# A change to a kernel

A Trainium2 kernel in Tile. Each change is traced through the code before it is run; then its result is given, and at the end why.

## The inputs

From the reference program:

~~~python
kernel_name = 'mk_gnn_resnorm_d1_gnn_r8_f15b8b'
def setup_inputs(seed: int=0):
    np.random.seed(seed)
    _w = jnp.asarray
    def _rec_inputs():
        import jax
        import jax.numpy as jnp
        _gk = jax.random.key(seed)
        x = -0.0002117 + 1 * jax.random.normal(jax.random.fold_in(_gk, 1), (6250, 256), jnp.float32)
        src = jax.random.randint(jax.random.fold_in(_gk, 2), (100000,), 0, 6250, jnp.int32)
        dst = jnp.minimum((6250 * jax.random.uniform(jax.random.fold_in(_gk, 3), (100000,)) ** 2.0).astype(jnp.int32), 49999)
        _o = jnp.argsort(dst, stable=True)
        src = src[_o]
        dst = dst[_o]
        return (x, src, dst)
    x, src, dst = _rec_inputs()
    def _L0_gnn_setup():
        import jax, jax.numpy as jnp
        import numpy as np
        N_NODES = 12500
        N_EDGES = 200000
        NFEAT, NHID, NCLASS = (256, 512, 256)
        def _init_params(key):
            ks = jax.random.split(key, 8)
            s = 0.02
            p = {'W1a': jax.random.normal(ks[0], (NFEAT, NHID), jnp.float32) * s, 'b1a': jnp.zeros((NHID,), jnp.float32), 'W1b': jax.random.normal(ks[1], (NHID, NHID), jnp.float32) * s, 'b1b': jnp.zeros((NHID,), jnp.float32), 'W2a': jax.random.normal(ks[2], (NHID, NHID), jnp.float32) * s, 'b2a': jnp.zeros((NHID,), jnp.float32), 'W2b': jax.random.normal(ks[3], (NHID, NCLASS), jnp.float32) * s, 'b2b': jnp.zeros((NCLASS,), jnp.float32), 'eps1': jnp.zeros((), jnp.float32), 'eps2': jnp.zeros((), jnp.float32)}
            return p
        def _gin_agg(h, src, dst, eps, n_nodes):
            agg = jax.ops.segment_sum(h[src], dst, num_segments=n_nodes)
            return (1.0 + eps) * h + agg
        key = jax.random.key(seed)
        kx, ke, kp = jax.random.split(key, 3)
        x = jax.random.normal(kx, (N_NODES, NFEAT), jnp.float32)
        edge_index = jax.random.randint(ke, (2, N_EDGES), 0, N_NODES, jnp.int64)
        inp = {'x': x, 'edge_index': edge_index}
        inp.update(_init_params(kp))
        return inp
    _L0_gnn_all = _L0_gnn_setup()
    _L0_gnn_in = {k: v for k, v in _L0_gnn_all.items() if k in ('W1a', 'b1a', 'W1b', 'b1b', 'W2a', 'b2a', 'W2b', 'b2b', 'eps1', 'eps2')}
    del _L0_gnn_all
    return {'x': x, 'src': src, 'dst': dst, 'L0_gnn_W1a': _L0_gnn_in['W1a'], 'L0_gnn_b1a': _L0_gnn_in['b1a'], 'L0_gnn_W1b': _L0_gnn_in['W1b'], 'L0_gnn_b1b': _L0_gnn_in['b1b'], 'L0_gnn_W2a': _L0_gnn_in['W2a'], 'L0_gnn_b2a': _L0_gnn_in['b2a'], 'L0_gnn_W2b': _L0_gnn_in['W2b'], 'L0_gnn_b2b': _L0_gnn_in['b2b'], 'L0_gnn_eps1': _L0_gnn_in['eps1'], 'L0_gnn_eps2': _L0_gnn_in['eps2']}
~~~

## The kernel

This version passes the check below. Parts that the changes do not touch are left out, as marked.

~~~python
import math
from contextlib import ExitStack
import concourse.bass as bass
import concourse.tile as tile
from concourse import mybir
from concourse.masks import make_identity
from concourse._compat import with_exitstack
F32 = mybir.dt.float32
I32 = mybir.dt.int32
AF = mybir.ActivationFunctionType
ALU = mybir.AluOpType
AX = mybir.AxisListType
P = 128
EPS_LN = 1e-5
GRP = 6
AHEAD = 20
HEAVY = 4
W = 10
RANGE = 4
PACE = 1.1
TILES = 4
SIGMAS = 6.5
NACC = 4
GGRP = 4
GAHEAD = 6
BLK = 512
def deviation(e, E):
    return SIGMAS * math.sqrt(max(e, 1) * max(1.0 - e / E, 0.0)) + 24
def counted(N, E):
    def node(e):
        return N * min((e + deviation(e, E)) / E, 1.0) ** 2
    def span(e, n):
        per = E * E / (2.0 * N * e)
        root = (SIGMAS + math.sqrt(SIGMAS * SIGMAS + 4 * n)) / 2
        return root * root / per + 2
    total = pairs = 0
    while node((total + GRP) * P) < HEAVY * P and span((total + GRP) * P, P) <= W:
        total += GRP
    while pairs + 2 <= total and span((pairs + 2) * P, 2 * P) <= W:
        pairs += 2
    return total, pairs
def places(N, E):
    step = GRP * P
    groups = -(-E // step)
    def node(e, side):
        return N * min(max((e + side * deviation(e, E)) / E, 0.0), 1.0) ** 2
    lo = [int(node(step * g, -1)) // P for g in range(groups)]
    hi = [min(int(node(step * g, 1)), N - 1) // P + 1 for g in range(groups)]
    return lo, hi
@with_exitstack
def tile_gin_residual_layernorm(
    ctx: ExitStack,
    tc: tile.TileContext,
    x: bass.AP,
# ... lines 55 to 67 left out
):
    nc = tc.nc
    N, D = x.shape
    E = src.shape[0]
    H = w1a.shape[1]
    KD, KH = D // P, H // P
    NT = -(-N // P)
    NCH = -(-E // P)
    lo, hi = places(N, E)
    NG = len(lo)
    NC, NC2 = counted(N, E)
    G0 = NC // GRP
    NCP = NG * GRP
    KM = max(h - l for l, h in zip(lo, hi)) + 1
    PAD = N
    ROWS = -(-(N + 1 + P) // P) * P
    const = ctx.enter_context(tc.tile_pool(name="const", bufs=1))
    dram = ctx.enter_context(tc.tile_pool(name="dram", bufs=1, space=bass.MemoryType.DRAM))
    h1 = dram.tile([N, H], F32, name="h1")
    srcs = const.tile([P, NCP], I32, name="srcs")
    dsti = const.tile([P, NCP], I32, name="dsti")
    dstf = const.tile([P, NCP], F32, name="dstf")
    slot = const.tile([P, NCP], F32, name="slot")
    nc.gpsimd.memset(srcs, 0)
    nc.gpsimd.memset(dsti, 0)
    ident = const.tile([P, P], F32, name="ident")
    make_identity(nc, ident)
    iota = const.tile([P, P], F32, name="iota")
    nc.gpsimd.iota(iota, pattern=[[1, P]], base=0, channel_multiplier=0,
                   allow_small_or_imprecise_dtypes=True)
    part = const.tile([P, 1], F32, name="part")
    nc.gpsimd.iota(part, pattern=[[0, 1]], base=0, channel_multiplier=1,
                   allow_small_or_imprecise_dtypes=True)
    first = const.tile([P, P], F32, name="first")
    nc.vector.memset(first, 0.0)
    nc.vector.memset(first[0:1, :], 1.0)
    ones = const.tile([P, 1], F32, name="ones")
    nc.vector.memset(ones, 1.0)
    lowest = const.tile([P, NG], F32, name="lowest")
    highest = const.tile([P, NG], F32, name="highest")
# ... lines 108 to 115 left out
    mask = const.tile([P, KM, NG], F32, name="mask")
    flag = const.tile([1, 1], I32, name="flag")
    near = const.tile([P, NC], F32, name="near")
    start = const.tile([1, NC], I32, name="start")
    with tc.tile_pool(name="prep", bufs=2) as prep, tc.tile_pool(
        name="prepp", bufs=2, space=bass.MemoryType.PSUM
    ) as prepp:
        full = E // P
        rest = E - full * P
        for a, to in ((dst, dsti), (src, srcs)):
            for c0 in range(0, NCH, P):
                m = min(P, NCH - c0)
                raw = prep.tile([P, P], I32, tag="raw", name="raw", bufs=4)
# ... lines 129 to 142 left out
                rawf = prep.tile([P, P], F32, tag="rawf", name="rawf", bufs=4)
                nc.vector.tensor_copy(rawf[:m], raw[:m])
                tp = prepp.tile([P, P], F32, tag="tp", name="tp")
# ... lines 146 to 148 left out
        sloti = prep.tile([P, NCP], I32, tag="sloti", name="sloti", bufs=1)
# ... lines 150 to 155 left out
        bp = prepp.tile([P, NG], F32, tag="bp", name="bp", bufs=1)
# ... lines 157 to 159 left out
        base = prep.tile([P, NG], F32, tag="base", name="base", bufs=1)
        nc.vector.tensor_copy(base, bp)
        basei = prep.tile([P, NG], I32, tag="basei", name="basei", bufs=1)
        nc.vector.tensor_copy(basei, base)
        tb = prep.tile([P, NG], I32, tag="tb", name="tb", bufs=1)
        nc.vector.tensor_scalar(tb, basei, 7, None, op0=ALU.arith_shift_right)
        wb = prep.tile([P, NG], I32, tag="wb", name="wb", bufs=1)
        nc.vector.tensor_scalar(wb, basei, P - 1, None, op0=ALU.bitwise_and)
        own = prep.tile([P, NG], F32, tag="own", name="own", bufs=1)
        nc.vector.scalar_tensor_tensor(own, wb, part, tb, op0=ALU.is_gt, op1=ALU.add)
# ... lines 170 to 172 left out
        diff = prep.tile([P, NG, GRP], F32, tag="diff", name="diff", bufs=1)
# ... lines 174 to 182 left out
        bad = prep.tile([P, 7], F32, tag="bad", name="bad", bufs=1)
        worst = prep.tile([P, 7], F32, tag="worst", name="worst", bufs=1)
        nc.vector.tensor_reduce(worst[:, 0:1], flat, axis=AX.X, op=ALU.max)
        nc.vector.tensor_reduce(worst[:, 1:2], flat, axis=AX.X, op=ALU.min)
        room = prep.tile([P, 2, NG], F32, tag="room", name="room", bufs=1)
# ... lines 188 to 192 left out
        cp = prepp.tile([P, NC], F32, tag="cp", name="cp", bufs=1)
# ... lines 194 to 206 left out
        nc.vector.tensor_reduce(worst[:, 6:7], dstf[:, :NC], axis=AX.X, op=ALU.max)
        nc.vector.tensor_scalar(bad[:, 4:5], worst[:, 4:5], float(W - 1), None, op0=ALU.is_gt)
        nc.vector.tensor_scalar(bad[:, 5:6], worst[:, 5:6], 0.0, None, op0=ALU.is_lt)
        nc.vector.tensor_scalar(
            bad[:, 6:7], worst[:, 6:7], float(HEAVY * P - 1), None, op0=ALU.is_gt
        )
        fp = prepp.tile([1, 7], F32, tag="fp", name="fp", bufs=1)
        nc.tensor.matmul(fp, ones, bad, start=True, stop=True)
        fsum = prep.tile([1, 1], F32, tag="fsum", name="fsum", bufs=1)
        nc.vector.tensor_reduce(fsum, fp, axis=AX.X, op=ALU.add)
        nc.vector.tensor_copy(flag, fsum)
    e1 = const.tile([P, 2], F32, name="e1")
    nc.scalar.dma_start(e1[:, 0:1], eps1.partition_broadcast(P))
    nc.scalar.dma_start(e1[:, 1:2], eps2.partition_broadcast(P))
    nc.vector.tensor_scalar(e1, e1, 1.0, None, op0=ALU.add)
    def weight(w, kk, width, name):
        t = const.tile([P, kk, width], F32, name=name)
        nc.scalar.dma_start(t, w.rearrange("(k p) f -> p k f", p=P))
        return t
    w1a_s = weight(w1a, KD, H, "w1a_s")
    w1b_s = weight(w1b, KH, H, "w1b_s")
    w2a_s = weight(w2a, KH, H, "w2a_s")
    w2b_s = weight(w2b, KH, D, "w2b_s")
    b1a_s = const.tile([P, KH], F32, name="b1a_s")
    b2a_s = const.tile([P, KH], F32, name="b2a_s")
    with nc.allow_non_contiguous_dma(reason="biases, one value per partition"):
        nc.scalar.dma_start(b1a_s, b1a.rearrange("(k p) -> p k", p=P))
        nc.scalar.dma_start(b2a_s, b2a.rearrange("(k p) -> p k", p=P))
    b1b_s = const.tile([P, H], F32, name="b1b_s")
    b2b_s = const.tile([P, D], F32, name="b2b_s")
    nc.scalar.dma_start(b1b_s, b1b.partition_broadcast(P))
    nc.scalar.dma_start(b2b_s, b2b.partition_broadcast(P))
    lneps = const.tile([P, 1], F32, name="lneps")
    nc.vector.memset(lneps, EPS_LN)
    def rows(t):
        return min(P, N - t * P)
    def norm(pool, y, m, r):
        st = pool.tile([P, 6], F32, tag="st", name="st", bufs=3)
        nc.vector.bn_stats(st[:m], y[:m])
        mv = pool.tile([P, 2], F32, tag="mv", name="mv", bufs=3)
        nc.vector.bn_aggr(mv[:m], st[:m])
        sd = pool.tile([P, 1], F32, tag="sd", name="sd", bufs=3)
        nc.scalar.activation(sd[:m], mv[:m, 1:2], AF.Sqrt, bias=lneps[:m])
        rs = pool.tile([P, 1], F32, tag="rs", name="rs", bufs=3)
        nc.vector.reciprocal(rs[:m], sd[:m])
        o = pool.tile([P, D], F32, tag="o", name="o", bufs=3)
        nc.vector.tensor_scalar(
            o[:m], y[:m], mv[:m, 0:1], rs[:m], op0=ALU.subtract, op1=ALU.mult
        )
        nc.sync.dma_start(out[r : r + m, :], o[:m])
    def ordered(ctx):
        psum = ctx.enter_context(tc.tile_pool(name="psum", bufs=2, space=bass.MemoryType.PSUM))
        odram = ctx.enter_context(
            tc.tile_pool(name="odram", bufs=1, space=bass.MemoryType.DRAM)
        )
        ctx.enter_context(tc.manual_schedule())
        iop = psum.tile([P, P], F32, tag="iop", name="iop", bufs=1)
        nc.vector.tensor_copy(iop, iota)
        order = list(range(G0, NG))
        chunks = [c for g in order for c in range(g * GRP, min((g + 1) * GRP, NCH))]
        NGC = len(chunks)
        place = {c: i for i, c in enumerate(chunks)}
        first_use, last_use = {}, {}
        for k, g in enumerate(order):
            for t in range(lo[g], min(hi[g], NT - 1) + 1):
                first_use.setdefault(t, k)
                last_use[t] = k
        heavy = list(range(HEAVY))
        apart = [t for t in heavy if t not in last_use]
        ts = sorted(last_use, key=last_use.get)
        tail = [t for t in ts if last_use[t] == len(order) - 1]
        ts = [t for t in ts if t not in tail]
        blocks = [sorted(apart)] if apart else []
        blocks += [sorted(ts[i : i + TILES]) for i in range(0, len(ts), TILES)]
        blocks.append(sorted(tail))
        ranges = [range(k, min(k + RANGE, NT)) for k in range(0, NT, RANGE)]
        counts = odram.tile([len(ranges), HEAVY, P, RANGE * P], F32, name="counts")
        def layer(number, ctx, table, width, scale, wa, ba, wb, wide, finish):
            kk = width // P
            edge = ctx.enter_context(tc.tile_pool(name=f"edge{number}", bufs=3))
            dense = ctx.enter_context(tc.tile_pool(name=f"dense{number}", bufs=2))
            acc = {}
            gathered = {}
            sels = {}
            left = {t: (len(ranges) if t < HEAVY else 0) for t in range(NT)}
            def seed(t):
                m = rows(t)
                a = edge.tile([P, width], F32, tag="acc", name="acc", bufs=16)
                if m < P:
                    nc.vector.memset(a, 0.0)
                nc.sync.dma_start(a[:m], table[t * P : t * P + m, :])
                nc.scalar.activation(a[:m], a[:m], AF.Copy, scale=scale[:m])
                acc[t] = a
            def gather(i):
                if i >= NGC:
                    return
                c = chunks[i]
                g = edge.tile([P, width], F32, tag="g", name="g", bufs=AHEAD + 2)
                nc.gpsimd.indirect_dma_start(
                    out=g, out_offset=None, in_=table,
                    in_offset=bass.IndirectOffsetOnAxis(ap=srcs[:, c : c + 1], axis=0),
                )
                gathered[c] = g
            def select(g):
                c0 = g * GRP
                n = min(GRP, NCH - c0)
                sel = edge.tile([P, GRP, P], F32, tag="sel", name="sel", bufs=4)
                nc.vector.tensor_tensor(
                    sel[:, :n, :], iop.unsqueeze(1).to_broadcast([P, n, P]),
                    slot[:, c0 : c0 + n].unsqueeze(2).to_broadcast([P, n, P]), op=ALU.is_equal,
                )
                sels[g] = sel
            def block(ts):
                nb = sum(rows(t) for t in ts)
                zt = dense.tile([P, kk, TILES * P], F32, tag="zt", name="zt")
                for i, t in enumerate(ts):
                    m = rows(t)
                    pt = psum.tile([P, kk, P], F32, tag="mm", name="pt", bufs=4)
                    a = acc.pop(t)
                    for k in range(kk):
                        nc.tensor.transpose(
                            pt[:, k, :m], a[:m, k * P : (k + 1) * P], ident[:m, :m]
                        )
                    nc.scalar.copy(zt[:, :, i * P : i * P + m], pt[:, :, :m])
                    yield 0.11 * kk
                ht = dense.tile([P, KH, TILES * P], F32, tag="ht", name="ht")
                for f in range(KH):
                    ph = psum.tile([P, TILES * P], F32, tag="mm", name="ph", bufs=4)
                    for k in range(kk):
                        nc.tensor.matmul(
                            ph[:, :nb], wa[:, k, f * P : (f + 1) * P], zt[:, k, :nb],
                            start=(k == 0), stop=(k == kk - 1),
                        )
                    nc.scalar.activation(ht[:, f, :nb], ph[:, :nb], AF.Relu, bias=ba[:, f : f + 1])
                    yield 0.00167 * kk * nb
                for i, t in enumerate(ts):
                    m = rows(t)
                    po = psum.tile([P, wide], F32, tag="mm", name="po", bufs=4)
                    for f in range(KH):
                        nc.tensor.matmul(
                            po[:m], ht[:, f, i * P : i * P + m], wb[:, f, :],
                            start=(f == 0), stop=(f == KH - 1),
                        )
                    finish(dense, t, m, po)
                    yield 0.00167 * KH * wide
            def products(table_of):
                for r, ks in enumerate(ranges):
                    n = len(ks)
                    xr = dense.tile([P, RANGE, width], F32, tag="xr", name="xr")
                    whole = min(n, N // P - ks[0])
                    if whole:
                        nc.sync.dma_start(
                            xr[:, :whole, :],
                            table[ks[0] * P : (ks[0] + whole) * P, :].rearrange(
                                "(k p) d -> p k d", p=P
                            ),
                        )
                    if whole < n:
                        k = ks[-1]
                        nc.sync.dma_start(xr[: rows(k), whole, :], table[k * P : N, :])
                    for t in heavy:
                        cf = dense.tile([P, RANGE, P], F32, tag="cf", name="cf", bufs=3)
                        table_of(cf, r, ks, t)
                        pm = psum.tile([P, width], F32, tag="pm", name="pm", bufs=3)
                        for i, k in enumerate(ks):
                            m = rows(k)
                            nc.tensor.matmul(
                                pm, cf[:m, i, :], xr[:m, i, :], start=(i == 0), stop=(i == n - 1)
                            )
                        nc.vector.tensor_tensor(acc[t], pm, acc[t], op=ALU.add)
                        left[t] -= 1
                        yield 0.00167 * n * width
            def load_counts(cf, r, ks, t):
                nc.sync.dma_start(
                    cf[:, : len(ks), :].rearrange("p k j -> p (k j)"),
                    counts[r, t, :, : len(ks) * P],
                )
            def counting():
                room = HEAVY * P + W
                at = edge.tile([P, NT, room], mybir.dt.uint16, tag="at", name="at", bufs=1)
                for k in range(0, NT, 7):
                    nc.vector.memset(at[:, k : k + 7, :], 0)
                    yield 1.0
                F16 = mybir.dt.float16
                wide = edge.tile([P, NT * W], F16, tag="wide", name="wide", bufs=1)
                nc.gpsimd.iota(wide, pattern=[[1, NT * W]], base=0, channel_multiplier=0,
                               allow_small_or_imprecise_dtypes=True)
                si = edge.tile([P, NC], I32, tag="si", name="si", bufs=2)
                nc.vector.tensor_scalar(si, srcs[:, :NC], P - 1, None, op0=ALU.bitwise_and)
                low = edge.tile([P, NC], F32, tag="low", name="low", bufs=1)
                nc.vector.tensor_copy(low, si)
                si = edge.tile([P, NC], I32, tag="si", name="si", bufs=2)
                nc.vector.tensor_scalar(si, srcs[:, :NC], 7, None, op0=ALU.arith_shift_right)
                place = edge.tile([P, NC], F32, tag="place", name="place", bufs=1)
                nc.vector.tensor_copy(place, si)
                nc.vector.scalar_tensor_tensor(
                    place, place, float(W), near, op0=ALU.mult, op1=ALU.add
                )
                yield 3.0
                todo = [(c, 2) for c in range(0, NC2, 2)] + [(c, 1) for c in range(NC2, NC)]
                ready = []
                sums = []
                def make(c, n):
                    pair = []
                    for i in range(c, c + n):
                        a = edge.tile([P, P], F16, tag="ca", name="ca", bufs=6)
                        nc.vector.tensor_scalar(
                            a, wide[:, :P], low[:, i : i + 1], None, op0=ALU.is_equal
                        )
                        b = edge.tile([P, NT * W], F16, tag="cb", name="cb", bufs=6)
                        nc.vector.tensor_scalar(
                            b, wide, place[:, i : i + 1], None, op0=ALU.is_equal
                        )
                        pair.append((a, b))
                    ready.append((c, pair))
                def add():
                    c, pc = sums.pop(0)
                    v = nc.values_load(
                        start[0:1, c : c + 1], engines=[mybir.EngineType.DVE],
                        min_val=0, max_val=HEAVY * P - 1,
                        skip_runtime_bounds_check_because="this path is taken only if destinations"
                        " of counted edges lie below HEAVY * P",
                    )
                    to = at[:, :, bass.ds(v, W)]
                    nc.vector.tensor_tensor(
                        to, pc.rearrange("p (k w) -> p k w", w=W), to, op=ALU.add
                    )
                make(*todo.pop(0))
                while ready:
                    if todo:
                        make(*todo.pop(0))
                    c, pair = ready.pop(0)
                    pc = psum.tile([P, NT * W], F32, tag="mm", name="pc", bufs=4)
                    for i, (a, b) in enumerate(pair):
                        nc.tensor.matmul(pc, a, b, start=(i == 0), stop=(i == len(pair) - 1))
                    if sums:
                        add()
                    sums.append((c, pc))
                    yield 0.5 * len(pair)
                add()
                def convert(cf, r, ks, t):
                    n = len(ks)
                    nc.scalar.copy(
                        cf[:, :n, :], at[:, ks[0] : ks[0] + n, t * P : (t + 1) * P]
                    )
                    nc.sync.dma_start(
                        counts[r, t, :, : n * P], cf[:, :n, :].rearrange("p k j -> p (k j)")
                    )
                yield from products(convert)
            todo = []
            credit = 0.0
            def pump(amount):
                nonlocal credit
                credit = min(credit + amount, 2.5)
                while todo and credit > 0:
                    try:
                        credit -= next(todo[0])
                    except StopIteration:
                        todo.pop(0)
            unseeded = sorted((t for t in first_use if t >= HEAVY), key=first_use.get)
            waiting = list(blocks)
            for i in range(min(AHEAD, NGC)):
                gather(i)
            for t in heavy:
                seed(t)
            select(order[0])
            select(order[1])
            work = 0.00167 * N * (kk + wide / P) * KH + 0.11 * kk * NT + 0.00167 * HEAVY * NT * width
            if number == 1:
                work += 3.0 + 0.5 * NC
            rate = PACE * work / NGC
            aside = counting() if number == 1 else products(load_counts)
            todo.append(aside)
            for k, g in enumerate(order):
                while unseeded and first_use[unseeded[0]] <= k + 3:
                    seed(unseeded.pop(0))
                if k + 2 < len(order):
                    select(order[k + 2])
                c0 = g * GRP
                cs = range(c0, min(c0 + GRP, NCH))
                pm = psum.tile([P, width], F32, tag="pm", name="pm", bufs=3)
                sel = sels.pop(g)
                for i, c in enumerate(cs):
                    gather(place[c] + AHEAD)
                    nc.tensor.matmul(
                        pm, sel[:, c - c0, :], gathered.pop(c),
                        start=(i == 0), stop=(i == len(cs) - 1),
                    )
                    if i < len(cs) - 1:
                        pump(rate)
                for t in range(lo[g], min(hi[g], NT - 1) + 1):
                    nc.vector.scalar_tensor_tensor(
                        acc[t], pm, mask[:, t - lo[g], g : g + 1], acc[t],
                        op0=ALU.mult, op1=ALU.add,
                    )
                for b in list(waiting):
                    if all(last_use.get(t, -1) <= k and not left[t] for t in b):
                        todo.insert(len(todo) - (aside in todo), block(b))
                        waiting.remove(b)
                pump(rate)
            while todo or waiting:
                pump(1.0)
                for b in list(waiting):
                    if not any(left[t] for t in b):
                        todo.append(block(b))
                        waiting.remove(b)
        def finish1(dense, t, m, po):
            y = dense.tile([P, H], F32, tag="h1t", name="h1t")
            nc.vector.tensor_tensor(y[:m], po[:m], b1b_s[:m], op=ALU.add)
            h = dense.tile([P, H], F32, tag="h1r", name="h1r", bufs=3)
            nc.scalar.activation(h[:m], y[:m], AF.Relu)
            nc.scalar.dma_start(h1[t * P : t * P + m, :], h[:m])
        def finish2(dense, t, m, po):
            r = dense.tile([P, D], F32, tag="r", name="r", bufs=3)
            nc.sync.dma_start(r[:m], x[t * P : t * P + m, :])
            y = dense.tile([P, D], F32, tag="y", name="y", bufs=3)
            nc.vector.tensor_tensor(y[:m], po[:m], b2b_s[:m], op=ALU.add)
            nc.vector.tensor_tensor(y[:m], y[:m], r[:m], op=ALU.add)
            norm(dense, y, m, t * P)
        with ExitStack() as inner:
            layer(1, inner, x, D, e1[:, 0:1], w1a_s, b1a_s, w1b_s, H, finish1)
        with ExitStack() as inner:
            layer(2, inner, h1[:, :], H, e1[:, 1:2], w2a_s, b2a_s, w2b_s, D, finish2)
    def general(ctx):
        gdram = ctx.enter_context(
            tc.tile_pool(name="gdram", bufs=1, space=bass.MemoryType.DRAM)
        )
        edge = ctx.enter_context(tc.tile_pool(name="gedge", bufs=3))
        dense = ctx.enter_context(tc.tile_pool(name="gdense", bufs=2))
        psum = ctx.enter_context(tc.tile_pool(name="gpsum", bufs=2, space=bass.MemoryType.PSUM))
        acc1 = [gdram.tile([ROWS, D], F32, name=f"acc1_{k}") for k in range(NACC)]
        acc2 = [gdram.tile([ROWS, H], F32, name=f"acc2_{k}") for k in range(NACC)]
        before = edge.tile([P, P], F32, name="before", bufs=1)
# ... lines 540 to 544 left out
        spare = edge.tile([P, 1], F32, name="spare", bufs=1)
        nc.vector.tensor_scalar(spare, part, float(N + 1), None, op0=ALU.add)
        to = edge.tile([P, NCP], F32, name="to", bufs=1)
        nc.vector.tensor_scalar(to, dstf, float(PAD), None, op0=ALU.min)
        nc.gpsimd.affine_select(
            out=to[:, full:], in_=to[:, full:], pattern=[[-P, NCP - full]],
            compare_op=ALU.is_ge, fill=float(PAD), base=E - 1 - full * P, channel_multiplier=-1,
        )
        move = edge.tile([P, NCP], F32, name="move", bufs=1)
        nc.vector.tensor_scalar(move, to, -1.0, spare, op0=ALU.mult, op1=ALU.add)
        add_to = edge.tile([P, NCP], I32, name="add_to", bufs=1)
        zeros = edge.tile([P, 1600], F32, name="zeros", bufs=1)
        nc.vector.memset(zeros, 0.0)
        def zero(acc, width):
            flat = acc.rearrange("(p r) d -> p (r d)", p=P)
            total = ROWS // P * width
            for o in range(0, total, 1600):
                n = min(1600, total - o)
                nc.scalar.dma_start(flat[:, o : o + n], zeros[:, :n])
        def zero_spare(acc, width):
            n = ROWS - N
            for r in range(0, n, P):
                m = min(P, n - r)
                nc.scalar.dma_start(acc[N + r : N + r + m, :], zeros[:m, :width])
# ... lines 569 to 571 left out
        for t in range(NT):
            m = rows(t)
            r = dense.tile([P, D], F32, tag="r", name="r", bufs=3)
            nc.sync.dma_start(r[:m], x[t * P : t * P + m, :])
            s = dense.tile([P, D], F32, tag="seed1", name="seed1", bufs=3)
# ... lines 577 to 581 left out
        def aggregate(table, width, accs, find_rows):
            gathered = {}
            def gather(c):
                g = edge.tile([P, width], F32, tag="g", name="g", bufs=GAHEAD + 2)
                nc.gpsimd.indirect_dma_start(
                    out=g, out_offset=None, in_=table,
                    in_offset=bass.IndirectOffsetOnAxis(ap=srcs[:, c : c + 1], axis=0),
                )
                gathered[c] = g
            for c in range(min(GAHEAD, NCH)):
                gather(c)
            for c0 in range(0, NCH, GGRP):
                n = min(GGRP, NCH - c0)
                cs = slice(c0, c0 + n)
                pt = psum.tile([P, GGRP, P], F32, tag="pt", name="pt")
# ... lines 597 to 600 left out
                sel = edge.tile([P, GGRP, P], F32, tag="sel", name="sel")
# ... lines 602 to 605 left out
                if find_rows:
                    earlier = edge.tile([P, GGRP], F32, tag="earlier", name="earlier")
                    for i in range(n):
                        scr = edge.tile([P, P], F32, tag="scr", name="scr")
# ... lines 610 to 613 left out
                    off = edge.tile([P, GGRP], F32, tag="off", name="off")
# ... lines 615 to 618 left out
                for i in range(n):
# ... lines 620 to 622 left out
                    ps = psum.tile([P, width], F32, tag="pm", name="pm")
                    nc.tensor.matmul(ps, sel[:, i, :], gathered.pop(c), start=True, stop=True)
                    m = edge.tile([P, width], F32, tag="m", name="m", bufs=6)
# ... lines 626 to 631 left out
        def mlp(accs, width, wa, ba, wb, wide, finish):
            kk = width // P
            for n0 in range(0, N, BLK):
                nb = min(BLK, N - n0)
                zt = dense.tile([P, kk, BLK], F32, tag="zt", name="zt")
                for o in range(0, nb, P):
                    m = min(P, nb - o)
                    parts = []
                    for a in accs:
                        p = dense.tile([P, width], F32, tag="part", name="part", bufs=NACC + 2)
# ... lines 642 to 645 left out
                    pt = psum.tile([P, kk, P], F32, tag="pt", name="pt")
# ... lines 647 to 651 left out
                ht = dense.tile([P, KH, BLK], F32, tag="ht", name="ht")
                for f in range(KH):
                    ph = psum.tile([P, BLK], F32, tag="ph", name="ph")
# ... lines 655 to 660 left out
                for o in range(0, nb, P):
                    m = min(P, nb - o)
                    po = psum.tile([P, wide], F32, tag="po", name="po")
# ... lines 664 to 669 left out
        def finish1(r, m, po):
            t = dense.tile([P, H], F32, tag="h1t", name="h1t")
            nc.vector.tensor_tensor(t[:m], po[:m], b1b_s[:m], op=ALU.add)
            h = dense.tile([P, H], F32, tag="h1r", name="h1r")
            nc.scalar.activation(h[:m], t[:m], AF.Relu)
            nc.scalar.dma_start(h1[r : r + m, :], h[:m])
            s = dense.tile([P, H], F32, tag="seed2", name="seed2")
            nc.vector.tensor_scalar(s[:m], h[:m], e1[:m, 1:2], None, op0=ALU.mult)
            nc.scalar.dma_start(acc2[0][r : r + m, :], s[:m])
        def finish2(r, m, po):
            res = dense.tile([P, D], F32, tag="r", name="r", bufs=3)
            nc.sync.dma_start(res[:m], x[r : r + m, :])
            y = dense.tile([P, D], F32, tag="y", name="y", bufs=3)
            nc.vector.tensor_tensor(y[:m], po[:m], b2b_s[:m], op=ALU.add)
            nc.vector.tensor_tensor(y[:m], y[:m], res[:m], op=ALU.add)
            norm(dense, y, m, r)
# ... lines 686 to 696 left out
_INS = ['x', 'src', 'dst', 'L0_gnn_W1a', 'L0_gnn_b1a', 'L0_gnn_W1b', 'L0_gnn_b1b', 'L0_gnn_W2a',
        'L0_gnn_b2a', 'L0_gnn_W2b', 'L0_gnn_b2b', 'L0_gnn_eps1', 'L0_gnn_eps2']
_OUTS = [((6250, 256), 'float32')]
def kernel(**inputs):
# ... lines 701 to 707 left out
    for name in _INS:
        a = _np.ascontiguousarray(inputs[name])
        arrays[f"in_{name}_dram"] = a
        args.append(nc.dram_tensor(f"in_{name}_dram", a.shape, _mybir.dt.from_np(a.dtype), kind="ExternalInput").ap())
    for i, (shape, dtype) in enumerate(_OUTS):
        dt = _mybir.dt.from_np(_np.dtype(dtype))
        args.append(nc.dram_tensor(f"out_{i}_dram", shape, dt, kind="ExternalOutput").ap())
# ... lines 715 to 720 left out
~~~

## The check

Each version is built for the chip and then run in the instruction-level simulator with its race detector on. The run must end, and the outputs must be finite and agree with the reference within bounds. A version can fail by a data race, a semaphore race, a deadlock, NaN or inf, wrong values, a read of memory that it has not written, or a refusal by the build. The simulator fills memory that was never written with NaN and refuses most reads of bytes that still belong to an earlier tile. Tile gives a tile its slot at its first write; tiles of one tag take their slots in the order in which the code first writes them, while other ready work may be reordered; a deadlock over slots is found when the kernel is built.

## Change 1, to the kernel above

~~~diff
--- before.py
+++ after.py
@@ -39,6 +39,9 @@
     while pairs + 2 <= total and span((pairs + 2) * P, 2 * P) <= W:
         pairs += 2
     return total, pairs
+def settled(N, E, chunk):
+    e = chunk * P
+    return int(N * max((e - deviation(e, E)) / E, 0.0) ** 2)
 def places(N, E):
     step = GRP * P
     groups = -(-E // step)
@@ -236,8 +239,6 @@
     b2b_s = const.tile([P, D], F32, name="b2b_s")
     nc.scalar.dma_start(b1b_s, b1b.partition_broadcast(P))
     nc.scalar.dma_start(b2b_s, b2b.partition_broadcast(P))
-    lneps = const.tile([P, 1], F32, name="lneps")
-    nc.vector.memset(lneps, EPS_LN)
     def rows(t):
         return min(P, N - t * P)
     def norm(pool, y, m, r):
@@ -245,10 +246,10 @@
         nc.vector.bn_stats(st[:m], y[:m])
         mv = pool.tile([P, 2], F32, tag="mv", name="mv", bufs=3)
         nc.vector.bn_aggr(mv[:m], st[:m])
-        sd = pool.tile([P, 1], F32, tag="sd", name="sd", bufs=3)
-        nc.scalar.activation(sd[:m], mv[:m, 1:2], AF.Sqrt, bias=lneps[:m])
         rs = pool.tile([P, 1], F32, tag="rs", name="rs", bufs=3)
-        nc.vector.reciprocal(rs[:m], sd[:m])
+        nc.vector.tensor_scalar(
+            rs[:m], mv[:m, 1:2], EPS_LN, -0.5, op0=ALU.add, op1=ALU.pow
+        )
         o = pool.tile([P, D], F32, tag="o", name="o", bufs=3)
         nc.vector.tensor_scalar(
             o[:m], y[:m], mv[:m, 0:1], rs[:m], op0=ALU.subtract, op1=ALU.mult
@@ -281,7 +282,7 @@
         blocks.append(sorted(tail))
         ranges = [range(k, min(k + RANGE, NT)) for k in range(0, NT, RANGE)]
         counts = odram.tile([len(ranges), HEAVY, P, RANGE * P], F32, name="counts")
-        def layer(number, ctx, table, width, scale, wa, ba, wb, wide, finish):
+        def layer(number, ctx, table, width, scale, wa, ba, wb, wide, prepare, finish):
             kk = width // P
             edge = ctx.enter_context(tc.tile_pool(name=f"edge{number}", bufs=3))
             dense = ctx.enter_context(tc.tile_pool(name=f"dense{number}", bufs=2))
@@ -291,7 +292,7 @@
             left = {t: (len(ranges) if t < HEAVY else 0) for t in range(NT)}
             def seed(t):
                 m = rows(t)
-                a = edge.tile([P, width], F32, tag="acc", name="acc", bufs=16)
+                a = edge.tile([P, width], F32, tag="acc", name="acc", bufs=14)
                 if m < P:
                     nc.vector.memset(a, 0.0)
                 nc.sync.dma_start(a[:m], table[t * P : t * P + m, :])
@@ -318,10 +319,11 @@
                 sels[g] = sel
             def block(ts):
                 nb = sum(rows(t) for t in ts)
+                early = prepare(dense, ts)
                 zt = dense.tile([P, kk, TILES * P], F32, tag="zt", name="zt")
                 for i, t in enumerate(ts):
                     m = rows(t)
-                    pt = psum.tile([P, kk, P], F32, tag="mm", name="pt", bufs=4)
+                    pt = psum.tile([P, kk, P], F32, tag="mm", name="pt", bufs=3)
                     a = acc.pop(t)
                     for k in range(kk):
                         nc.tensor.transpose(
@@ -331,7 +333,7 @@
                     yield 0.11 * kk
                 ht = dense.tile([P, KH, TILES * P], F32, tag="ht", name="ht")
                 for f in range(KH):
-                    ph = psum.tile([P, TILES * P], F32, tag="mm", name="ph", bufs=4)
+                    ph = psum.tile([P, TILES * P], F32, tag="mm", name="ph", bufs=3)
                     for k in range(kk):
                         nc.tensor.matmul(
                             ph[:, :nb], wa[:, k, f * P : (f + 1) * P], zt[:, k, :nb],
@@ -341,41 +343,54 @@
                     yield 0.00167 * kk * nb
                 for i, t in enumerate(ts):
                     m = rows(t)
-                    po = psum.tile([P, wide], F32, tag="mm", name="po", bufs=4)
+                    po = psum.tile([P, wide], F32, tag="mm", name="po", bufs=3)
                     for f in range(KH):
                         nc.tensor.matmul(
                             po[:m], ht[:, f, i * P : i * P + m], wb[:, f, :],
                             start=(f == 0), stop=(f == KH - 1),
                         )
-                    finish(dense, t, m, po)
+                    finish(dense, t, m, po, early)
                     yield 0.00167 * KH * wide
-            def products(table_of):
-                for r, ks in enumerate(ranges):
+            def products(turns, table_of):
+                loaded = {}
+                factors = []
+                def load(i):
+                    r, t = turns[i]
+                    ks = ranges[r]
                     n = len(ks)
-                    xr = dense.tile([P, RANGE, width], F32, tag="xr", name="xr")
-                    whole = min(n, N // P - ks[0])
-                    if whole:
-                        nc.sync.dma_start(
-                            xr[:, :whole, :],
-                            table[ks[0] * P : (ks[0] + whole) * P, :].rearrange(
-                                "(k p) d -> p k d", p=P
-                            ),
-                        )
-                    if whole < n:
-                        k = ks[-1]
-                        nc.sync.dma_start(xr[: rows(k), whole, :], table[k * P : N, :])
-                    for t in heavy:
-                        cf = dense.tile([P, RANGE, P], F32, tag="cf", name="cf", bufs=3)
-                        table_of(cf, r, ks, t)
-                        pm = psum.tile([P, width], F32, tag="pm", name="pm", bufs=3)
-                        for i, k in enumerate(ks):
-                            m = rows(k)
-                            nc.tensor.matmul(
-                                pm, cf[:m, i, :], xr[:m, i, :], start=(i == 0), stop=(i == n - 1)
+                    if (i == 0 or turns[i - 1][0] != r):
+                        xr = dense.tile([P, RANGE, width], F32, tag="xr", name="xr", bufs=4 - number)
+                        whole = min(n, N // P - ks[0])
+                        if whole:
+                            nc.sync.dma_start(
+                                xr[:, :whole, :],
+                                table[ks[0] * P : (ks[0] + whole) * P, :].rearrange(
+                                    "(k p) d -> p k d", p=P
+                                ),
                             )
-                        nc.vector.tensor_tensor(acc[t], pm, acc[t], op=ALU.add)
-                        left[t] -= 1
-                        yield 0.00167 * n * width
+                        if whole < n:
+                            k = ks[-1]
+                            nc.sync.dma_start(xr[: rows(k), whole, :], table[k * P : N, :])
+                        loaded[0] = xr
+                    cf = dense.tile([P, RANGE, P], F32, tag="cf", name="cf", bufs=4)
+                    table_of(cf, r, ks, t)
+                    factors.append((loaded[0], cf))
+                load(0)
+                for i, (r, t) in enumerate(turns):
+                    if i + 1 < len(turns):
+                        load(i + 1)
+                    xr, cf = factors.pop(0)
+                    ks = ranges[r]
+                    pm = psum.tile([P, width], F32, tag="pm", name="pm", bufs=3)
+                    for j, k in enumerate(ks):
+                        m = rows(k)
+                        nc.tensor.matmul(
+                            pm, cf[:m, j, :], xr[:m, j, :],
+                            start=(j == 0), stop=(j == len(ks) - 1),
+                        )
+                    nc.vector.tensor_tensor(acc[t], pm, acc[t], op=ALU.add)
+                    left[t] -= 1
+                    yield 0.00167 * len(ks) * width
             def load_counts(cf, r, ks, t):
                 nc.sync.dma_start(
                     cf[:, : len(ks), :].rearrange("p k j -> p (k j)"),
@@ -404,6 +419,12 @@
                 )
                 yield 3.0
                 todo = [(c, 2) for c in range(0, NC2, 2)] + [(c, 1) for c in range(NC2, NC)]
+                end = {}
+                for t in heavy:
+                    end[t] = next(
+                        (i for i, (c, n) in enumerate(todo)
+                         if settled(N, E, c + n) >= (t + 1) * P), len(todo) - 1
+                    )
                 ready = []
                 sums = []
                 def make(c, n):
@@ -431,19 +452,6 @@
                     nc.vector.tensor_tensor(
                         to, pc.rearrange("p (k w) -> p k w", w=W), to, op=ALU.add
                     )
-                make(*todo.pop(0))
-                while ready:
-                    if todo:
-                        make(*todo.pop(0))
-                    c, pair = ready.pop(0)
-                    pc = psum.tile([P, NT * W], F32, tag="mm", name="pc", bufs=4)
-                    for i, (a, b) in enumerate(pair):
-                        nc.tensor.matmul(pc, a, b, start=(i == 0), stop=(i == len(pair) - 1))
-                    if sums:
-                        add()
-                    sums.append((c, pc))
-                    yield 0.5 * len(pair)
-                add()
                 def convert(cf, r, ks, t):
                     n = len(ks)
                     nc.scalar.copy(
@@ -452,7 +460,37 @@
                     nc.sync.dma_start(
                         counts[r, t, :, : n * P], cf[:, :n, :].rearrange("p k j -> p (k j)")
                     )
-                yield from products(convert)
+                def step():
+                    if todo:
+                        make(*todo.pop(0))
+                    c, pair = ready.pop(0)
+                    if sums:
+                        add()
+                    pc = psum.tile([P, NT * W], F32, tag="pc", name="pc", bufs=1)
+                    for i, (a, b) in enumerate(pair):
+                        nc.tensor.matmul(pc, a, b, start=(i == 0), stop=(i == len(pair) - 1))
+                    sums.append((c, pc))
+                total = len(todo)
+                make(*todo.pop(0))
+                steps = 0
+                product = iter(())
+                for t in heavy:
+                    n = end[t] + 1 - steps
+                    for i in range(n):
+                        step()
+                        steps += 1
+                        yield 0.5 + 0.2 * (steps < end[0])
+                        for _ in range((i + 1) * len(ranges) // n - i * len(ranges) // n):
+                            yield next(product, 0.0)
+                    yield from product
+                    if steps == total:
+                        while sums:
+                            add()
+                    else:
+                        step()
+                        steps += 1
+                    product = products([(r, t) for r in range(len(ranges))], convert)
+                yield from product
             todo = []
             credit = 0.0
             def pump(amount):
@@ -473,11 +511,18 @@
             select(order[1])
             work = 0.00167 * N * (kk + wide / P) * KH + 0.11 * kk * NT + 0.00167 * HEAVY * NT * width
             if number == 1:
-                work += 3.0 + 0.5 * NC
+                work += 10.0 + 0.5 * (NC2 / 2 + NC - NC2)
             rate = PACE * work / NGC
-            aside = counting() if number == 1 else products(load_counts)
+            by_range = [(r, t) for r in range(len(ranges)) for t in heavy]
+            aside = counting() if number == 1 else products(by_range, load_counts)
             todo.append(aside)
+            if number == 2:
+                for _ in range(4):
+                    pump(2.5)
             for k, g in enumerate(order):
+                if k == len(order) - 1:
+                    while todo:
+                        pump(1.0)
                 while unseeded and first_use[unseeded[0]] <= k + 3:
                     seed(unseeded.pop(0))
                 if k + 2 < len(order):
@@ -500,7 +545,7 @@
                         op0=ALU.mult, op1=ALU.add,
                     )
                 for b in list(waiting):
-                    if all(last_use.get(t, -1) <= k and not left[t] for t in b):
+                    if all(last_use.get(t, -1) < k and not left[t] for t in b):
                         todo.insert(len(todo) - (aside in todo), block(b))
                         waiting.remove(b)
                 pump(rate)
@@ -510,23 +555,30 @@
                     if not any(left[t] for t in b):
                         todo.append(block(b))
                         waiting.remove(b)
-        def finish1(dense, t, m, po):
+        def prepare1(dense, ts):
+            return None
+        def finish1(dense, t, m, po, early):
             y = dense.tile([P, H], F32, tag="h1t", name="h1t")
             nc.vector.tensor_tensor(y[:m], po[:m], b1b_s[:m], op=ALU.add)
-            h = dense.tile([P, H], F32, tag="h1r", name="h1r", bufs=3)
+            h = dense.tile([P, H], F32, tag="h1r", name="h1r")
             nc.scalar.activation(h[:m], y[:m], AF.Relu)
             nc.scalar.dma_start(h1[t * P : t * P + m, :], h[:m])
-        def finish2(dense, t, m, po):
-            r = dense.tile([P, D], F32, tag="r", name="r", bufs=3)
-            nc.sync.dma_start(r[:m], x[t * P : t * P + m, :])
+        def prepare2(dense, ts):
+            rs = {}
+            for t in ts:
+                rs[t] = dense.tile([P, D], F32, tag="r", name="r", bufs=2 * TILES)
+                nc.sync.dma_start(rs[t][: rows(t)], x[t * P : t * P + rows(t), :])
+            return rs
+        def finish2(dense, t, m, po, early):
+            r = early[t]
             y = dense.tile([P, D], F32, tag="y", name="y", bufs=3)
             nc.vector.tensor_tensor(y[:m], po[:m], b2b_s[:m], op=ALU.add)
             nc.vector.tensor_tensor(y[:m], y[:m], r[:m], op=ALU.add)
             norm(dense, y, m, t * P)
         with ExitStack() as inner:
-            layer(1, inner, x, D, e1[:, 0:1], w1a_s, b1a_s, w1b_s, H, finish1)
+            layer(1, inner, x, D, e1[:, 0:1], w1a_s, b1a_s, w1b_s, H, prepare1, finish1)
         with ExitStack() as inner:
-            layer(2, inner, h1[:, :], H, e1[:, 1:2], w2a_s, b2a_s, w2b_s, D, finish2)
+            layer(2, inner, h1[:, :], H, e1[:, 1:2], w2a_s, b2a_s, w2b_s, D, prepare2, finish2)
     def general(ctx):
         gdram = ctx.enter_context(
             tc.tile_pool(name="gdram", bufs=1, space=bass.MemoryType.DRAM)
~~~

### Trace

**Step 1. Hunks in order.**
- `settled(N, E, chunk)`: a new Python helper, no device access.
- `lneps` and its memset are removed from `const`.
- `norm`: `sd`, the ScalarE `Sqrt` and `reciprocal` give way to one VectorE `tensor_scalar` with `op0=ALU.add, op1=ALU.pow` into `rs`.
- `layer` gains `prepare`. Tag `acc` goes from 16 to 14 slots.
- `block`: calls `prepare` first; PSUM tag `mm` (`pt`, `ph`, `po`) goes from 4 to 3 slots; `finish` receives `early`.
- `products`: takes `turns` and loads one turn ahead; `xr` has `bufs=4 - number`, `cf` has 4.
- `counting`: `end[t]` per heavy tile; `pc` gets its own PSUM tag with `bufs=1`; `add()` now precedes the `pc` matmul; products of tile t run among the steps of t+1.
- Pacing: new `work`, four early pumps in layer 2, a drain before the last group, and `< k` in the block test.
- `h1r` falls to the pool's 2 slots; `prepare2` loads `r` with 8 slots at the start of a block.

**Step 2. PSUM banks.** `iop` is [128,128] fp32, one bank. `mm` is at most 512 fp32, 3 banks. `pm` is 512 fp32 in layer 2, 3 banks. `pc` is NT·W = 49·10 = 490 fp32, 1960 bytes, one bank. The sum is 1+3+3+1 = 8, the same as the earlier 1+4+3.

**Step 3. Does the single `pc` slot close a cycle?** `step()` writes `add()` for the previous `pc` before the new tile's first matmul. Trip 1: `sums` is empty, the matmul fills pc0. Trip 2: `add()` reads pc0 on VectorE, then pc1 is written. The last `pc` is read by `while sums: add()`. The reader always stands before the next writer, and `add()` needs only what is written before it, among it the earlier matmul and earlier accesses of `at`.

**Step 4. The step counts.** In `counted`, node(e) < 512 needs e + deviation(e) < 28622. At e = 27648 the deviation is about 943, the sum 28591; at e = 28416 it fails. So NC = 216 and G0 = 36. `span(e, 256)` is 383.2/per + 2 with per = 800000/e, so it stays ≤ 10 up to about e = 16700 and NC2 = 130. `todo` holds 65 pairs and 86 singles, total = 151.
- t=0: e − deviation ≥ 14311 first holds at chunk 118, so end[0] = 58.
- t=1: the bound 20239 is met at chunk 165 (21120 − 863 = 20257), so end[1] = 99.
- t=2: the bound 24787 is met at chunk 201, so end[2] = 135.
- t=3: the bound 28622 is not met by chunk 216, so the default gives end[3] = 150.

The values of n are 59, 40, 35 and 14, all positive, so `// n` is safe. The counter runs 59→60, 100→101, 136→137, then 151 = total, and `ready.pop(0)` never meets an empty list.

**Step 5. Are the counts of tile t complete when `convert` reads `at`?** After the loop, steps 0..end[t] have run and entry end[t] still sits in `sums`. The extra `step()` adds it before `products(...)` is made. Later entries begin at chunk c+n, whose first destination lies at or above `settled`, 6.5 deviations below the mean, hence ≥ (t+1)·128. Destinations are sorted, so later windows `at[:, :, bass.ds(v, W)]` start past tile t's columns, provided `start` holds the chunk's first destination; the lines that write `start` are left out. Each `product` yields 13 times, the inner loop draws 13 values, and `yield from product` ends it, so `left[t]` falls from 13 to 0.

**Step 6. `products` slots.** In layer 1 each turn has a new r, so each `load` makes an `xr` (3 slots) and a `cf` (4); two of each are live in program order. For r = 12, ks = [48], whole = min(1, 48−48) = 0, rows(48) = 106: `xr[:106, 0, :]` is written and `xr[:m, j, :]` reads the same rows. In layer 2, `xr` has 2 slots: load(4) takes the second while turn 3 reads the first, and load(8) follows all of r=0's matmuls. `load_counts` reads `counts[r, t, :, :n*P]`, which `convert` wrote for all 13×4 pairs before layer 1's drain ended.

**Step 7. `< k` and the drain.** A block with last use k is queued at k+1, after its mask updates. Blocks left at the end are caught by the final `while todo or waiting`, where every update has been written. The drain at the last group empties `aside`. Tag `r`: a generator body, `prepare` included, starts at its first `next`, and only `todo[0]` advances, so a block's four loads follow the previous block's finishes; 8 slots cover two blocks.

**Step 8. `acc` at 14 slots.** The heavy tiles 0..3 hold four slots until their products in `aside` are done, and blocks are inserted ahead of `aside`. With g from 36 to 130, near g = 100 the deviation is about 890 edges, which is ±0.67 tile, and three groups of lookahead add 1.7 tiles. Open tiles number about 5 or 6. Up to 3 finished tiles wait for their block to fill, and a queued block holds up to 4. The rough peak is 4+6+3+4 = 17 if all coincide while `aside` is unfinished, and 13, just under 14, once the heavy tiles are popped. Under `tc.manual_schedule()` a fifteenth seed written before a releasing transpose could form a cycle. The exact count depends on `pump` credit over 566 chunks and is not settled by this estimate, so the fault stays possible.

**Step 9. SBUF growth per partition.** Layer 1: `xr` +4 KiB, `cf` +2, `h1r` −2, `acc` −2, net +2 KiB. Layer 2: `cf` +2, `r` +5, `acc` −4, net +3 KiB. A rough layer 1 sum: `at` 49·522·2 = 51156 bytes, `g` 22 KiB, `acc` 14, `sel` 12, `ca`/`cb` about 7.5, small tiles 5, dense about 52, `const` about 46 with the printed tiles. That is near 208 KiB, the usable figure in the Trainium skill's "SBUF — State Buffer". `KM` and lines 108 to 115 leave the total unformed in bytes, so a refusal for space is possible.

**Step 10. Is `ALU.pow` legal here?** The new line pairs `add` with `pow` on VectorE with immediates `EPS_LN` and −0.5. `mv[:m, 1:2]` is written by `bn_aggr`, and the variance plus 1e-5 is positive, so the value would be finite and equal the old result. The Trainium skill does not say whether `tensor_scalar` accepts `pow`. Its "Trainium Architecture — The Big Picture" lists transcendentals such as sqrt as what VectorE is not for, and "ScalarE: Activation LUTs" gives the route for an inverse square root as VectorE reciprocal together with a `Sqrt` activation, the two instructions this hunk removes. No other line of the kernel uses `pow`. The instruction is emitted in every `norm` call of both paths, so a refusal would meet every build.

**Step 11. Weighing.** The data flow closes in steps 2 to 7. Three build-time risks remain: the `pow` instruction and the SBUF total, both a refusal, and the `acc` cycle, a deadlock. The `pow` instruction has no support in the engine's described role and appears independent of schedule, so with the tight space it ranks first; the slot cycle is only possible. The forecast is that the build refuses the kernel.

Verdict before the run: the build refuses it (chance of passing: 33 in 100).

### Result

The version deadlocked.

~~~text
DeadlockException: Deadlock detected!
Tile acc_3544 (needed by I-3545, InstDMACopy from kernel.py::298) is waiting for a slot of tag 'acc' (without tag= or offset=, a tile's tag is its name) of pool 'edge1' (bufs=14); all of that tag's slots are held by acc_1168, acc_1607, acc_2118, acc_2413, acc_2736, acc_3032, acc_3328, acc_472, acc_475, acc_478, acc_481, acc_488, acc_491, acc_603.
Tile pc_3584 (needed by I-3585, InstMatmult from kernel.py::471) is waiting for a slot of tag 'pc' (without tag= or offset=, a tile's tag is its name) of pool 'psum' (bufs=1); all of that tag's slots are held by pc_3542.
Tile g_3617 (needed by I-3620, InstDMACopy from kernel.py::306) is waiting for a slot of tag 'g' (without tag= or offset=, a tile's tag is its name) of pool 'edge1' (bufs=22); all of that tag's slots are held by g_3259, g_3264, g_3289, g_3304, g_3320, g_3334, g_3359, g_3385, g_3390, g_3395, g_3420, g_3454, g_3485, g_3490, g_3505, g_3521, g_3526, g_3550, g_3566, g_3571, g_3597, g_3602.
If the tiles on a line above must be live at the same time, raise bufs= for their tag or give some of them another tag.
  line 767, in kernel: with _tile.TileContext(nc) as tc:
~~~

## Trying a fix

Step 8 found it: acc_3544 is the fifteenth seed in edge1's 14 slots. The grouping puts tile 3, used from group 36, with tiles 4 to 6, so `left[3]` holds them too. A repair must free those three; grouping all heavy tiles does, without more SBUF.

~~~diff
--- before.py
+++ after.py
@@ -274,6 +274,6 @@
                 last_use[t] = k
         heavy = list(range(HEAVY))
-        apart = [t for t in heavy if t not in last_use]
-        ts = sorted(last_use, key=last_use.get)
+        apart = list(heavy)
+        ts = sorted((t for t in last_use if t not in apart), key=last_use.get)
         tail = [t for t in ts if last_use[t] == len(order) - 1]
         ts = [t for t in ts if t not in tail]
~~~

Blocks become 0 to 3, 4 to 7, 8 to 11 and so on. Recounting first and last uses gives at most eight or nine open light tiles beside four heavy ones, 12 or 13 of 14 slots. Tile 3 still waits for its last masked update. The `pc` and `g` waits should be consequences of the stalled seed. `pow` remains a risk that the deadlock may have hidden. Chance of passing: 77 in 100.

The patched version was refused by the build.

~~~text
DOES NOT COMPILE: (TensorScalarPtr: I-8591)Source Kernel "kernel:"File "kernel.py",line 250 [INTERNAL_ERROR] [NCC_IXCG864] ISA check failed
 6# 0x0000559E8FA7759B in bin/walrus_driver
[cut]
~~~

### A second try, on top of the first

The run shows no `acc` deadlock: with the first patch the build went past slot assignment to code generation, where a fault shows that the deadlock hid. The message, cut at its end, names a TensorScalarPtr at line 250 that fails the ISA check. Counting from the change's hunk start at 246, `bn_stats`, `mv`, `bn_aggr` and `rs` take 246 to 249, so 250 is the `tensor_scalar` in `norm` with `op0=ALU.add, op1=ALU.pow`. `pow` occurs at no other printed line, while `add` is used in accepted forms elsewhere, so `pow` is the likely refused part. A repair can supply the inverse square root without `pow`. The Trainium skill's page "ScalarE: Activation LUTs" gives `Sqrt` there and the reciprocal on VectorE, so `lneps`, `sd` and those two instructions return.

~~~diff
--- before.py
+++ after.py
@@ -240,4 +240,6 @@
     nc.scalar.dma_start(b1b_s, b1b.partition_broadcast(P))
     nc.scalar.dma_start(b2b_s, b2b.partition_broadcast(P))
+    lneps = const.tile([P, 1], F32, name="lneps")
+    nc.vector.memset(lneps, EPS_LN)
     def rows(t):
         return min(P, N - t * P)
@@ -247,8 +249,8 @@
         mv = pool.tile([P, 2], F32, tag="mv", name="mv", bufs=3)
         nc.vector.bn_aggr(mv[:m], st[:m])
+        sd = pool.tile([P, 1], F32, tag="sd", name="sd", bufs=3)
+        nc.scalar.activation(sd[:m], mv[:m, 1:2], AF.Sqrt, bias=lneps[:m])
         rs = pool.tile([P, 1], F32, tag="rs", name="rs", bufs=3)
-        nc.vector.tensor_scalar(
-            rs[:m], mv[:m, 1:2], EPS_LN, -0.5, op0=ALU.add, op1=ALU.pow
-        )
+        nc.vector.reciprocal(rs[:m], sd[:m])
         o = pool.tile([P, D], F32, tag="o", name="o", bufs=3)
         nc.vector.tensor_scalar(
~~~

The restored instructions are those of the passing kernel, so the ISA check has no `pow` left to refuse. They add one small `const` tile and three small `sd` slots, and the previous build had already placed its tiles. `sd` is written and read within each `norm` call, so it closes no slot cycle. What remains is the first simulated run of the reordered counting and products, where a wrong value or a race could still show. Chance of passing: 86 in 100.

The patched version passed the check.

The second run confirms that the version without `pow` builds and passes in the simulator; it was not run on a chip. The regrouping cures the slot fault and keeps `bufs=14`. The first try's "must free those three" is too strict: by the trip counts below, 16 slots would also serve if they fit in SBUF. The regrouping gives up finishing tiles 0 to 2 before tile 3's counts, and the second patch gives up the change's `norm` on VectorE alone. No run tested `pow` without the fused `add`, so which part the ISA check rejects is inferred.

## Why change 1 failed

Two rules decide the case. From the first message: under `tc.manual_schedule()`, a tile beyond `bufs` needs a release that the written order does not hold behind it. `first_use[14]` is 30, so tile 14 is seeded at k = 27, but `last_use[10]` is 27 and `< k` queues tiles 7 to 10 only at k = 28. The old `<= k` would have queued them at the end of trip 27, still after that seed, so 14 slots are too few under either test. `left[2]` is still above 0 at k = 27, so neither earlier block can run. With 16 slots, the original's seventeenth seed came at k = 32, after `<= k` had queued that block at k = 27.

Regrouped, tiles 4 to 7 have last use k = 18 and are queued at k = 19, before tile 12 is seeded at k = 22.

From the second message: each engine instruction must pass the back end's ISA check, which the fused `add` and `pow` did not. The `Sqrt` activation and `reciprocal` had kept `norm` clear of it.

On a chip. The build stops while the instructions are being ordered, so no program exists and nothing reaches a chip.

The trace in hindsight. Step 8 reached the right tag but stopped at "depends on `pump` credit over 566 chunks and is not settled by this estimate". It estimated near g = 100 and assumed only "the heavy tiles 0..3 hold four slots". Listing `blocks` shows tiles 4, 5 and 6 tied to tile 3, so seven slots are pinned. `places` then fixes the overflow at g = 63. Whether the counting is finished there follows from the yields: `rate` is about 0.84, so the 27 groups of six pumps before that seed pay for about 136, while with Step 4's `end` values `left[2]` reaches 0 only after about 158.

Step 10's doubt about `pow` was sound: once the deadlock was gone, the build refused that instruction. Step 11 ranked it first, but the slot fault stopped the build earlier, and that was called "only possible". The refusal for space in Step 9 did not come: the patched version builds with 14 `acc` slots.

To carry over. When a change lowers `bufs` of a tag whose tiles are allocated ahead and released in batches, list the batches and, for each allocation n beyond `bufs`, compare the point in the code's order where it is written with the point where release number n − `bufs` is written. A deadlock found while the kernel is ordered leaves later checks unrun, so weigh a doubtful instruction separately.
